# A change to a kernel

A Trainium2 kernel in raw Bass. Each change is traced through the code before it is run; then its result is given, and at the end why.

## The inputs

From the reference program:

~~~python
kernel_name = 'mk_adaln_ffn_d1_seqx_r8_1f7107'
~~~

The reference program's inputs, by name, type and shape:

~~~text
x: float32 [32, 32, 256]
itok_B_1_198: int32 [32]
L0_cond_weights: float32 [200, 32, 32]
L0_ffn_gate_w: float32 [256, 8]
L0_ffn_w1: float32 [8, 256, 1024]
L0_ffn_b1: float32 [8, 1024]
L0_ffn_w2: float32 [8, 1024, 256]
L0_ffn_b2: float32 [8, 256]
L0_ffn_wd: float32 [8, 256, 32]
L0_ffn_wu: float32 [8, 32, 256]
L0_ffn_sw1: float32 [256, 1024]
L0_ffn_sb1: float32 [1024]
L0_ffn_sw2: float32 [1024, 256]
L0_ffn_sb2: float32 [256]
L0_ffn_swd: float32 [256, 32]
L0_ffn_swu: float32 [32, 256]
~~~

## The kernel

This version passes the check below. Parts that the changes do not touch are left out, as marked.

~~~python
from contextlib import ExitStack
import concourse.bass as bass
from concourse import mybir
F32 = mybir.dt.float32
F32R = mybir.dt.float32r
BF16 = mybir.dt.bfloat16
I32 = mybir.dt.int32
U32 = mybir.dt.uint32
ALU = mybir.AluOpType
ACT = mybir.ActivationFunctionType
AX_X = mybir.AxisListType.X
P = 128
B, C, D = 32, 32, 256
T = B * C
NT = T // P
SPT = P // C
E, K = 8, 2
H = 4 * D
RANK = 32
CAP = int(T * 1.25 / E)
SLOTS = K * CAP
SHARED_SCALE = 0.2
KD = D // P
NF = H // P
HT = NF + 1
HALF = T // 2
HTILES = HALF // P
ROW = D + 4
VALUES = 3
ST = (SLOTS + P - 1) // P
ST_ROWS = [min(P, SLOTS - s * P) for s in range(ST)]
CHUNKS = 4
LATE_LO = 1
FC = H // CHUNKS
FT = NF // CHUNKS
FEW = 2 * P + P // 4
STEP = P // 8
COUNT_AT = 4
ROWS_FROM = E // 2
STEPS_AT = (2, 4)
SIZES = [FEW - STEP * sum(r >= s for s in STEPS_AT) for r in range(E)]
WARM_UP = 7
ACT_DIAG = 1
PAST_END = float(1 << 20)
N_BIAS1, N_SBIAS1 = E * NF, NF
N_BIAS = N_BIAS1 + N_SBIAS1
LOW = 3 * RANK
def build(nc, x, itok, cond_w, gate_w, w1, b1, w2, b2, wd, wu, sw1, sb1, sw2, sb2, swd, swu, out, slot_rows, cond_rows):
    with ExitStack() as ctx:
        def sb(name, shape, dt=F32):
            return ctx.enter_context(nc.sbuf_tensor(name, shape, dt))
        def bank(name):
            return ctx.enter_context(nc.psum_tensor(name, [P, 512], F32))
        def sem(name):
            return ctx.enter_context(nc.semaphore(name))
        hid_ps = [bank(f"hid_ps{i}") for i in range(3)]
        y_ps = [bank(f"y_ps{i}") for i in range(2)]
        turn_ps = [bank(f"turn_ps{i}") for i in range(2)]
        row_ps = bank("row_ps")
        ident = sb("ident", [P, P])
        before = sb("before", [P, P], BF16)
        ones = sb("ones", [P, P], BF16)
        rank_of = sb("rank_of", [P, NT, E])
        used = sb("used", [P, K, E])
        used_by = sb("used_by", [P, E])
        count16 = sb("count16", [P, K, E])
        tie = sb("tie", [P, E])
        is_more = sb("is_more", [P, E, E])
        rank_at = sb("rank_at", [P, E])
        has_rank = sb("has_rank", [P, E, E])
        order = sb("order", [P, E], I32)
        row_of = sb("row_of", [P, E, E])
        col_of = sb("col_of", [P, E, E])
        steps_down = sb("steps_down", [P, 2, E])
        rank_tok = sb("rank_tok", [P, NT, K])
        bias_s = sb("bias_s", [P, E, NF])
        most_used = sb("most_used", [P, 1], I32)
        used_raw = sb("used_raw", [P, K, E])
        place_number = sb("place_number", [P, P])
        tile_number = sb("tile_number", [P, NT, K, ST])
        spare_row = sb("spare_row", [P, E, ST])
        itok_col = sb("itok_col", [B, 1], I32)
# ... lines 83 to 107 left out
        bias_rows = sb("bias_rows", [P, P])
        bias_t = sb("bias_t", [P, N_BIAS])
        less_high = sb("less_high", [P, 1])
        empty_row = sb("empty_row", [P, D])
        x_in = sb("x_in", [P, NT, D])
        cond_g = sb("cond_g", [B, C * C])
        cond_diag = sb("cond_diag", [P, NT, P])
        token_row = sb("token_row", [P, NT, D])
        base = sb("base", [P, NT, D])
# ... lines 117 to 126 left out
        y_row = sb("y_row", [P, ST, D])
        w1_raw = sb("w1_raw", [P, KD, H])
        wd_raw = sb("wd_raw", [P, KD, RANK])
        w2_raw = sb("w2_raw", [P, NF, D])
        wu_raw = sb("wu_raw", [P, D])
        w1_h = [sb(f"w1_h{i}", [P, KD, H], F32R) for i in range(2)]
        w1_l = [sb(f"w1_l{i}", [P, KD, H], F32R) for i in range(2)]
        wd_h = [sb(f"wd_h{i}", [P, KD, 3, RANK], F32R) for i in range(2)]
        wd_l = [sb(f"wd_l{i}", [P, KD, 3, RANK], F32R) for i in range(2)]
        w2_h = [sb(f"w2_h{i}", [P, NF, D], F32R) for i in range(2)]
        w2_l = [sb(f"w2_l{i}", [P, NF, D], F32R) for i in range(2)]
        wu_s = [sb(f"wu_s{i}", [P, D], F32R) for i in range(2)]
        gelu_f = sb("gelu_f", [P, 3, HALF])
        scores = gelu_f[0:2 * E, :, :].rearrange("p r n -> p (r n)")[:, 0:T]
        cond_t = gelu_f[0:C, :, :].rearrange("p r n -> p (r n)")[:, 0:C * B]
        hid_h = sb("hid_h", [P, NF, HALF], F32R)
        hid_l = sb("hid_l", [P, NF, HALF], F32R)
        low_s = sb("low_s", [P, HALF], F32R)
        itok_in = sem("itok_in")
        x_loaded = [sem(f"x_loaded{h}") for h in range(2)]
        gate_in = sem("gate_in")
        biases_in = sem("biases_in")
        w1_in = sem("w1_in")
        wd_in = sem("wd_in")
        w2_in = sem("w2_in")
        wu_in = sem("wu_in")
        cond_in = sem("cond_in")
        w1b_in = sem("w1b_in")
        slots_in = [sem(f"slots_in{i}") for i in range(2)]
        x_rows_out = [sem(f"x_rows_out{h}") for h in range(2)]
        spare_out = sem("spare_out")
        base_out = sem("base_out")
        combined = sem("combined")
        consts = sem("consts")
        ident_made = sem("ident_made")
        empty_made = sem("empty_made")
        diag_zero = sem("diag_zero")
        cond_turned = sem("cond_turned")
        diag_dve = sem("diag_dve")
        diag_act = sem("diag_act")
        xct_made = sem("xct_made")
        xct_hi = sem("xct_hi")
        xct_lo = sem("xct_lo")
        rows_made = sem("rows_made")
        rows_copied = sem("rows_copied")
        rows_zero = sem("rows_zero")
        low_ready = sem("low_ready")
        gate_hi = sem("gate_hi")
        gate_lo = sem("gate_lo")
        logits_made = sem("logits_made")
        scores_made = sem("scores_made")
        scores_copied = sem("scores_copied")
        bias_turned = sem("bias_turned")
        bias_ready = sem("bias_ready")
        route = sem("route")
        centred = sem("centred")
        expd_made = sem("expd_made")
        chosen_made = sem("chosen_made")
        pos_made = sem("pos_made")
        places_known = sem("places_known")
        ranking = sem("ranking")
        used_copied = sem("used_copied")
        order_known = sem("order_known")
        rank_ready = sem("rank_ready")
        bias_picked = sem("bias_picked")
        bias_sorted = sem("bias_sorted")
        keyed_made = sem("keyed_made")
        at_place_made = sem("at_place_made")
        map_made = sem("map_made")
        used_known = sem("used_known")
        w1_hi = sem("w1_hi")
        w1_lo = sem("w1_lo")
        wd_hi = sem("wd_hi")
        wd_lo = sem("wd_lo")
        w2_hi = sem("w2_hi")
        w2_lo = sem("w2_lo")
        wu_hi = sem("wu_hi")
        wu_lo = sem("wu_lo")
        hid_made = sem("hid_made")
        hid_gelu = sem("hid_gelu")
        hid_split = sem("hid_split")
        y_made = sem("y_made")
        base_done = sem("base_done")
        y_copied = sem("y_copied")
        y_turned = sem("y_turned")
        y_weighted = sem("y_weighted")
        slots_turned = sem("slots_turned")
        slots_hi = sem("slots_hi")
        slots_lo = sem("slots_lo")
        side_math = sem("side_math")
        slots_sided = sem("slots_sided")
        x_v = x.rearrange("b c f -> (b c) f").rearrange("(t p) f -> p t f", p=P)
        out_v = out[0:T, :].rearrange("(t p) f -> p t f", p=P)
        spare_v = out[T:T + SLOTS, :].rearrange("(p j) f -> p j f", p=64)
        cond_v = cond_w.rearrange("s c d -> s (c d)")
        cond_dc = cond_g[:, :].rearrange("b (c d) -> b d c", c=C)
        diag_v = cond_t.rearrange("c (d t g) -> c g t d", d=C, g=SPT)
        sw1_v = sw1.rearrange("(k p) f -> p k f", p=P)
        x_rows = slot_rows.rearrange("a b -> (a b)")[0:T * D].rearrange("(t f) -> t f", f=D)
        x_rows_v = x_rows.rearrange("(t p) f -> p t f", p=P)
        w1_v = w1.rearrange("e (k p) f -> e p k f", p=P)
        w2_v = w2.rearrange("e (t p) f -> e p t f", p=P)
        wd_v = wd.rearrange("e (k p) r -> e p k r", p=P)
        def hid_count(u, j):
            return u * HT + (j + 1)
        def hid_before(v):
            return v * HT
        def hid_ring(u):
            return hid_ps + [row_ps, y_ps[1], turn_ps[1]] if u == 0 else hid_ps
        def hid_bank(u, j):
            return hid_ring(u)[j % len(hid_ring(u))]
        rows_bank = [y_ps[0], y_ps[1], row_ps]
        rows_tiles = [ST - 1] + list(range(ST - 1))
        TURNED_AT = 2
        def y_before(v):
            return 2 * HTILES + sum(KD if e < ROWS_FROM else ST for e in range(v - 2))
        block = ctx.enter_context(nc.Block())
        @block.sync
        def _(sp):
            at_rank = {}
            def load_first(v):
                if v == 1:
                    sp.wait_ge(order_known, 1)
                at_rank[v] = sp.value_load(order[0:1, v - 1:v], min_val=0, max_val=E - 1)
                e = at_rank[v]
                sp.wait_ge(w1_lo, v * CHUNKS)
                sp.dma_start(w1_raw[:, :, :], w1_v[e]).then_inc(w1_in, 16)
                sp.wait_ge(wd_lo, v)
                sp.dma_start(wd_raw[:, :, :], wd_v[e]).then_inc(wd_in, 16)
                sp.wait_ge(wu_lo, v)
                for g in range(3):
                    sp.dma_start(wu_raw[g * RANK:(g + 1) * RANK, :], wu[e]).then_inc(wu_in, 16)
                sp.dma_start(wu_raw[LOW:LOW + 2, :], b2[e].partition_broadcast(2)).then_inc(wu_in, 16)
            def load_second(v):
                sp.wait_ge(w2_lo, v * CHUNKS)
                sp.dma_start(w2_raw[:, :, :], w2_v[at_rank[v]]).then_inc(w2_in, 16)
            sp.dma_start(itok_col[:, :], itok.rearrange("(b a) -> b a", a=1)).then_inc(itok_in, 16)
            sp.dma_start(x_in[:, 0:HTILES, :], x_v[:, 0:HTILES, :]).then_inc(x_loaded[0], 16)
            sp.dma_start(gate_raw[:, :, :], gate_w.rearrange("(k p) e -> p k e", p=P)).then_inc(gate_in, 16)
            sp.dma_start(wd_raw[:, :, :], swd.rearrange("(k p) r -> p k r", p=P)).then_inc(wd_in, 16)
            sp.wait_ge(cond_in, 16)
            sp.dma_start(x_in[:, HTILES:NT, :], x_v[:, HTILES:NT, :]).then_inc(x_loaded[1], 16)
            sp.dma_start(w1_raw[:, :, H // 2:H], sw1_v[:, :, H // 2:H]).then_inc(w1b_in, 16)
            sp.dma_start(w2_raw[:, :, :], sw2.rearrange("(t p) f -> p t f", p=P)).then_inc(w2_in, 16)
            for g in range(3):
                sp.dma_start(wu_raw[g * RANK:(g + 1) * RANK, :], swu).then_inc(wu_in, 16)
            sp.wait_ge(rows_zero, 1)
            sp.dma_start(wu_raw[LOW:LOW + 2, :], sb2.partition_broadcast(2)).then_inc(wu_in, 16)
            for h in range(2):
                sp.wait_ge(rows_copied, (h + 1) * NT // 4)
                half = slice(h * HTILES, (h + 1) * HTILES)
                sp.dma_start(x_rows_v[:, half, :], token_row[:, half, :]).then_inc(x_rows_out[h], 16)
            load_first(1)
            load_second(1)
            sp.wait_ge(empty_made, 1)
            sp.dma_start(spare_v, empty_row[0:64, :].unsqueeze(1).to_broadcast([64, SLOTS // 64, D])).then_inc(spare_out, 16)
            for h in range(2):
                sp.wait_ge(base_done, (h + 1) * HTILES)
                sp.dma_start(out_v[:, h * HTILES:(h + 1) * HTILES, :],
                             base[:, h * HTILES:(h + 1) * HTILES, :]).then_inc(base_out, 16)
                if h == 0:
                    load_first(2)
                    load_second(2)
            for e in range(2, E):
                load_first(e + 1)
                load_second(e + 1)
            sp.wait_ge(spare_out, 16)
            sp.wait_ge(base_out, 32)
            sp.wait_ge(combined, 16 * ST * E)
        @block.gpsimd
        def _(pool):
# ... lines 298 to 303 left out
            pool.indirect_dma_start(
                out=cond_g[:, :], out_offset=None, in_=cond_v,
                in_offset=bass.IndirectOffsetOnAxis(ap=itok_col[:, 0:1].bitcast(U32), axis=0)).then_inc(cond_in, 16)
            pool.memset(empty_row[:, :], 0.0).then_inc(empty_made, 1)
            pool.iota(rank_of[:, :, :], pattern=[[0, NT], [-1, E]], base=E, channel_multiplier=0,
# ... lines 309 to 320 left out
            for i in range(2):
                pool.memset(slot_in[i][:, ST - 1, :], 0.0).then_inc(consts, 1)
            pool.iota(row_of[:, :, :], pattern=[[1, E], [0, E]], base=0, channel_multiplier=0,
                      allow_small_or_imprecise_dtypes=True).then_inc(consts, 1)
            pool.iota(col_of[:, :, :], pattern=[[0, E], [1, E]], base=0, channel_multiplier=0,
                      allow_small_or_imprecise_dtypes=True).then_inc(consts, 1)
            def wd_hi_part(v, par):
                if v >= 2:
                    pool.wait_ge(hid_made, hid_before(v))
                pool.wait_ge(wd_in, 16 * (v + 1))
                pool.tensor_copy(wd_h[par][:, :, :, :], wd_raw[:, :, :].unsqueeze(2).to_broadcast(
                    [P, KD, 3, RANK])).then_inc(wd_hi, 1)
            def wu_hi_part(v, par):
                if v >= 2:
                    pool.wait_ge(y_made, y_before(v))
                pool.wait_ge(wu_in, 64 * (v + 1))
                pool.tensor_copy(wu_s[par][:, :], wu_raw[:, :]).then_inc(wu_hi, 1)
            def gather(e, par):
                if e >= 2:
                    pool.wait_ge(slots_turned, (e - 1) * KD)
                for s in range(ST):
                    n = ST_ROWS[s]
                    pool.indirect_dma_start(
                        out=slot_in[par][0:n, s, :], out_offset=None, in_=x_rows,
                        in_offset=bass.IndirectOffsetOnAxis(ap=slot_src[0:n, e, s:s + 1].bitcast(U32),
                                                            axis=0)).then_inc(slots_in[par], 16)
            def combine(e, par):
                pool.wait_ge(y_weighted, e * ST + 1)
                if e > 0:
                    pool.wait_ge(combined, e * (16 * ST))
                for i, s in enumerate(rows_tiles if e >= ROWS_FROM else range(ST)):
                    n = ST_ROWS[s]
                    if i > 0:
                        pool.wait_ge(y_weighted, e * ST + i + 1)
                    pool.indirect_dma_start(
                        out=out, out_offset=bass.IndirectOffsetOnAxis(ap=slot_tok[0:n, e, s:s + 1].bitcast(U32), axis=0),
                        in_=y_row[0:n, s, :], in_offset=None,
                        compute_op=ALU.add).then_inc(combined, 16)
            wd_hi_part(0, 0)
            wu_hi_part(0, 0)
            ranks = [0]
            def rank(ins):
                ranks[0] += 1
                ins.then_inc(ranking, 1)
                pool.wait_ge(ranking, ranks[0])
            def rank_experts():
                pool.wait_ge(used_copied, 1)
                pool.wait_ge(consts, 11)
                rank(pool.tensor_scalar(count16[:, :, :], used_raw[:, :, :], float(CAP), float(E), ALU.min, ALU.mult))
                rank(pool.tensor_tensor(tie[:, :], count16[:, 0, :], count16[:, 1, :], ALU.add))
                rank(pool.tensor_tensor(tie[:, :], tie[:, :], col_of[:, 0, :], ALU.subtract))
                rank(pool.tensor_tensor(is_more[:, :, :], tie[:, :].unsqueeze(1).to_broadcast([P, E, E]),
                                        tie[:, :].unsqueeze(2).to_broadcast([P, E, E]), ALU.subtract))
                rank(pool.tensor_scalar(is_more[:, :, :], is_more[:, :, :], 0.0, None, ALU.is_gt))
                rank(pool.tensor_tensor(is_more[:, :, 0:4], is_more[:, :, 0:4], is_more[:, :, 4:8], ALU.add))
                rank(pool.tensor_tensor(is_more[:, :, 0:2], is_more[:, :, 0:2], is_more[:, :, 2:4], ALU.add))
                rank(pool.tensor_tensor(rank_at[:, :], is_more[:, :, 0], is_more[:, :, 1], ALU.add))
                rank(pool.tensor_tensor(has_rank[:, :, :], rank_at[:, :].unsqueeze(1).to_broadcast([P, E, E]),
                                        row_of[:, :, :], ALU.subtract))
                rank(pool.tensor_scalar(has_rank[:, :, :], has_rank[:, :, :], 0.0, None, ALU.is_equal))
                rank(pool.tensor_tensor(is_more[:, :, :], has_rank[:, :, :], col_of[:, :, :], ALU.mult))
                rank(pool.tensor_tensor(is_more[:, :, 0:4], is_more[:, :, 0:4], is_more[:, :, 4:8], ALU.add))
                rank(pool.tensor_tensor(is_more[:, :, 0:2], is_more[:, :, 0:2], is_more[:, :, 2:4], ALU.add))
                rank(pool.tensor_tensor(tie[:, :], is_more[:, :, 0], is_more[:, :, 1], ALU.add))
                pool.tensor_copy(order[:, :], tie[:, :]).then_inc(order_known, 1)
                for i, s in enumerate(STEPS_AT):
                    ins = pool.tensor_scalar(steps_down[:, i, :], rank_at[:, :], float(s), float(STEP), ALU.is_ge, ALU.mult)
                ins.then_inc(rank_ready, 1)
            rank_experts()
            pool.wait_ge(places_known, 1)
            for k in range(K):
                for t in range(NT):
                    pool.tensor_scalar(at_place[:, t, k, :], place_number[:, :], place_of[:, t, k:k + 1], None,
                                       ALU.is_equal).then_inc(at_place_made, 1)
            wd_hi_part(1, 1)
            wu_hi_part(1, 1)
            pool.wait_ge(slots_sided, 1)
            for h in range(2):
                pool.wait_ge(x_rows_out[h], 16)
            gather(0, 0)
            gather(1, 1)
            def period(e, par, split=True):
                if split and e + 2 < E:
                    gather(e + 2, par)
                if split:
                    wd_hi_part(e + 2, par)
                    wu_hi_part(e + 2, par)
                if e == 1:
                    pool.wait_ge(base_out, 32)
                    pool.wait_ge(spare_out, 16)
                if e > 0:
                    combine(e - 1, 1 - par)
            for e in range(E - 1):
                period(e, e % 2)
            period(7, 1, split=False)
            combine(7, 1)
        @block.scalar
        def _(act):
            act.dma_start(w1_raw[:, :, 0:H // 2], sw1_v[:, :, 0:H // 2]).then_inc(w1_in, 16)
            act.dma_start(bias_rows[0:N_BIAS1, :], b1.rearrange("e (t p) -> (e t) p", p=P)).then_inc(biases_in, 16)
            act.dma_start(bias_rows[N_BIAS1:N_BIAS1 + N_SBIAS1, :],
                          sb1.rearrange("(t p) -> t p", p=P)).then_inc(biases_in, 16)
            def w1_chunk(v, par, c):
                if c == 0:
                    act.wait_ge(w1_in, 16 * (v + 1))
                act.activation(w1_h[par][:, :, c * FC:(c + 1) * FC], w1_raw[:, :, c * FC:(c + 1) * FC],
                               ACT.Copy).then_inc(w1_hi, 1)
            def w2_chunk(v, par, c):
                if c == 0:
                    act.wait_ge(w2_in, 16 * (v + 1))
                    if v >= 2:
                        act.wait_ge(y_made, y_before(v))
                act.activation(w2_h[par][:, c * FT:(c + 1) * FT, :], w2_raw[:, c * FT:(c + 1) * FT, :],
                               ACT.Copy).then_inc(w2_hi, 1)
            act.wait_ge(gate_in, 16)
            act.activation(gate2[:, :, 0:E], gate_raw[:, :, :], ACT.Copy).then_inc(gate_hi, 1)
            for c in range(CHUNKS // 2):
                w1_chunk(0, 0, c)
            act.wait_ge(diag_zero, 1)
            act.wait_ge(cond_turned, 1)
            for g in range(SPT - ACT_DIAG, SPT):
                rows = slice(g * C, (g + 1) * C)
                act.activation(cond_diag[rows, :, rows], diag_v[:, g, :, :], ACT.Copy).then_inc(diag_act, 1)
            act.wait_ge(bias_turned, 1)
            act.activation(bias_t[:, :], row_ps[:, 0:N_BIAS], ACT.Copy).then_inc(bias_ready, 1)
            def xct_hi_half(h):
                for k in range(KD):
                    act.wait_ge(xct_made, h * KD + k + 1)
                    src = hid_ps[k] if h == 0 else turn_ps[k]
                    act.activation(xct_h[:, k, h * HALF:(h + 1) * HALF], src[:, :], ACT.Copy).then_inc(xct_hi, 1)
            row_banks = [y_ps[0], y_ps[1], row_ps, hid_ps[2]]
            def copy_rows(b):
                act.wait_ge(rows_made, b + 1)
                act.activation(token_row[:, 2 * b:2 * b + 2, :],
                               row_banks[b][:, :].rearrange("p (t f) -> p t f", t=2), ACT.Copy).then_inc(rows_copied, 1)
            xct_hi_half(0)
            act.wait_ge(w1b_in, 16)
            w1_chunk(0, 0, CHUNKS // 2)
            xct_hi_half(1)
            w1_chunk(0, 0, CHUNKS // 2 + 1)
            copy_rows(0)
            w2_chunk(0, 0, 0)
            copy_rows(1)
            w2_chunk(0, 0, 1)
            copy_rows(2)
            copy_rows(3)
            for c in range(CHUNKS // 2, CHUNKS):
                w2_chunk(0, 0, c)
            act.wait_ge(centred, 1)
            act.activation(expd[:, :, :], logits[:, :, :], ACT.Exp).then_inc(expd_made, 1)
            def gelu_tile(u, j, n, bias):
                act.wait_ge(hid_made, hid_count(u, j))
                if u == 0 and j < 3:
                    pass
                else:
                    act.wait_ge(hid_split, hid_count(u, j) - 3)
                src = hid_bank(u, j)
                if j == 0:
                    act.activation(gelu_f[2 * RANK:3 * RANK, 0, 0:n], src[2 * RANK:3 * RANK, 0:n], ACT.Gelu)
                    act.activation(low_s[0:LOW, 0:n], src[0:LOW, 0:n], ACT.Gelu).then_inc(hid_gelu, 1)
                else:
                    act.activation(gelu_f[:, j % 3, 0:n], src[:, 0:n], ACT.Gelu, bias=bias(j - 1))
                    act.activation(hid_h[:, j - 1, 0:n], src[:, 0:n], ACT.Gelu, bias=bias(j - 1)).then_inc(hid_gelu, 1)
            def slots_hi_part():
                for k in range(KD):
                    act.activation(xs_h[:, k, :], turn_ps[k][:, 0:SLOTS], ACT.Copy).then_inc(slots_hi, 1)
            shared_bias = lambda f: bias_t[:, N_BIAS1 + f:N_BIAS1 + f + 1]
            for j in range(HT):
                gelu_tile(0, j, HALF, shared_bias)
                if j == COUNT_AT:
                    act.wait_ge(pos_made, 1)
                    act.activation(used_raw[:, :, :], turn_ps[0][:, NT * K * E:(NT + 1) * K * E].rearrange(
                        "p (k e) -> p k e", k=K), ACT.Copy).then_inc(used_copied, 1)
            for c in range(CHUNKS):
                w1_chunk(1, 1, c)
# ... lines 496 to 502 left out
            def period(e, par, split=True):
# ... lines 504 to 513 left out
                for m in range(KD if e < ROWS_FROM else 0):
                    act.wait_ge(y_made, 2 * HTILES + (e * KD + (m + 1)))
                    act.activation(y_t[:, m, :], y_ps[m][:, 0:SLOTS], ACT.Copy).then_inc(y_copied, 1)
            period(0, 0)
            for e in range(1, E - 1):
# ... lines 519 to 521 left out
        def _(dve):
            dve.memset(wu_raw[LOW:P, :], 0.0).then_inc(rows_zero, 1)
            dve.memset(cond_diag[:, :, :], 0.0).then_inc(diag_zero, 1)
            dve.memset(less_high[:, :], 0.0)
            dve.memset(low_s[LOW:P, :].bitcast(F32), 0.0).then_inc(low_ready, 1)
            dve.wait_ge(low_ready, 1)
            dve.memset(less_high[RANK:2 * RANK, :], -1.0)
            dve.memset(less_high[LOW:LOW + 1, :], -1.0)
            dve.memset(low_s[LOW:LOW + 2, :].bitcast(F32), 1.0).then_inc(low_ready, 1)
            dve.wait_ge(gate_in, 16)
            dve.wait_ge(gate_hi, 1)
            dve.tensor_tensor(gate2[:, :, E:2 * E], gate_raw[:, :, :], gate2[:, :, 0:E].bitcast(F32),
                              ALU.subtract).then_inc(gate_lo, 1)
            def w1_chunk(c, par, v):
                dve.wait_ge(w1_hi, v * CHUNKS + c + 1)
                cols = slice(c * FC, (c + 1) * FC)
                dve.tensor_tensor(w1_l[par][:, :, cols], w1_raw[:, :, cols], w1_h[par][:, :, cols].bitcast(F32),
                                  ALU.subtract).then_inc(w1_lo, 1)
            def w2_chunk(c, par, v):
                dve.wait_ge(w2_hi, v * CHUNKS + c + 1)
                rows = slice(c * FT, (c + 1) * FT)
                dve.tensor_tensor(w2_l[par][:, rows, :], w2_raw[:, rows, :], w2_h[par][:, rows, :].bitcast(F32),
                                  ALU.subtract).then_inc(w2_lo, 1)
            def wd_part(par, v):
                dve.wait_ge(wd_hi, v + 1)
                dve.tensor_tensor(wd_l[par][:, :, :, :], wd_raw[:, :, :].unsqueeze(2).to_broadcast([P, KD, 3, RANK]),
                                  wd_h[par][:, :, :, :].bitcast(F32), ALU.subtract).then_inc(wd_lo, 1)
            def wu_part(par, v):
                dve.wait_ge(wu_hi, v + 1)
                dve.wait_ge(low_ready, 2)
                dve.scalar_tensor_tensor(out=wu_s[par][:, :], in0=wu_s[par][:, :].bitcast(F32), scalar=less_high[:, 0:1],
                                         in1=wu_raw[:, :], op0=ALU.mult, op1=ALU.add).then_inc(wu_lo, 1)
            def split_tile(u, j, n):
                dve.wait_ge(hid_gelu, hid_count(u, j))
                if j == 0:
                    lo = slice(2 * RANK, 3 * RANK)
                    dve.tensor_tensor(low_s[lo, 0:n], gelu_f[lo, 0, 0:n], low_s[lo, 0:n].bitcast(F32),
                                      ALU.subtract).then_inc(hid_split, 1)
                else:
                    dve.tensor_tensor(hid_l[:, j - 1, 0:n], gelu_f[:, j % 3, 0:n], hid_h[:, j - 1, 0:n].bitcast(F32),
                                      ALU.subtract).then_inc(hid_split, 1)
            dve.wait_ge(cond_in, 16)
            dve.transpose(cond_t, cond_dc).then_inc(cond_turned, 1)
            dve.wait_ge(cond_turned, 1)
            for g in range(SPT - ACT_DIAG):
                rows = slice(g * C, (g + 1) * C)
                dve.tensor_copy(cond_diag[rows, :, rows], diag_v[:, g, :, :]).then_inc(diag_dve, 1)
            for c in range(CHUNKS // 2):
                w1_chunk(c, 0, 0)
            wd_part(0, 0)
            def xct_lo_half(h):
                for k in range(KD):
                    dve.wait_ge(xct_hi, h * KD + k + 1)
                    src = hid_ps[k] if h == 0 else turn_ps[k]
                    cols = slice(h * HALF, (h + 1) * HALF)
                    dve.tensor_tensor(xct_l[:, k, cols], src[:, :], xct_h[:, k, cols].bitcast(F32),
                                      ALU.subtract).then_inc(xct_lo, 1)
            def copy_scores(h):
                dve.wait_ge(scores_made, h + 1)
                dve.tensor_copy(scores[:, h * HALF:(h + 1) * HALF], hid_ps[h][0:2 * E, :]).then_inc(scores_copied, 1)
            xct_lo_half(0)
            w1_chunk(CHUNKS // 2, 0, 0)
            xct_lo_half(1)
            copy_scores(0)
            w1_chunk(CHUNKS // 2 + 1, 0, 0)
            copy_scores(1)
            for c in range(CHUNKS // 2):
                w2_chunk(c, 0, 0)
            steps = [0]
            def step(ins):
                steps[0] += 1
                ins.then_inc(route, 1)
                dve.wait_ge(route, steps[0])
            def over_e(ap):
                return ap.unsqueeze(2).to_broadcast([P, NT, E])
            dve.wait_ge(logits_made, 1)
            step(dve.tensor_reduce(logits[:, :, :], turn_ps[0][:, 0:NT * 2 * E].rearrange(
                "p (t part e) -> p t e part", t=NT, part=2), AX_X, ALU.add))
            step(dve.tensor_reduce(top[:, :], logits[:, :, :], AX_X, ALU.max))
            dve.tensor_tensor(logits[:, :, :], logits[:, :, :], over_e(top[:, :]), ALU.subtract).then_inc(centred, 1)
            def choose(k):
                if k == 0:
                    dve.wait_ge(expd_made, 1)
                    step(dve.tensor_reduce(denom[:, :], expd[:, :, :], AX_X, ALU.add))
                    step(dve.reciprocal(denom[:, :], denom[:, :]))
                    dve.wait_ge(consts, 11)
                else:
                    step(dve.scalar_tensor_tensor(out=expd[:, :, :], in0=chosen[:, :, 0, :], scalar=-4.0,
                                                  in1=expd[:, :, :], op0=ALU.mult, op1=ALU.add))
# ... lines 611 to 616 left out
            def make_values():
                dve.engine_nop().then_inc(chosen_made, 1)
                step(dve.tensor_copy(values[:, :, :, 1].bitcast(F32R), weight[:, :, :]))
                step(dve.tensor_tensor(values[:, :, :, 2], weight[:, :, :], values[:, :, :, 1], ALU.subtract))
# ... lines 621 to 652 left out
            def value_tokens():
                for k in range(K):
                    dve.tensor_tensor(key_values[k],
                                      keyed[:, :, k, :, :].rearrange("p t e s -> p t (e s)").unsqueeze(2).to_broadcast(
                                          [P, NT, VALUES, E * ST]),
                                      values[:, :, k, :].unsqueeze(3).to_broadcast([P, NT, VALUES, E * ST]),
                                      ALU.mult).then_inc(keyed_made, 1)
                step(dve.tensor_tensor(used_by[:, :], used[:, 0, :], used[:, 1, :], ALU.add))
                for i in range(len(STEPS_AT)):
                    step(dve.tensor_tensor(used_by[:, :], used_by[:, :], steps_down[:, i, :], ALU.add))
                dve.tensor_reduce(most_used[:, :], used_by[:, :], AX_X, ALU.max).then_inc(used_known, 1)
            def sort_biases():
                picks = y_t[:, :, :].rearrange("p k n -> p (k n)")[:, 0:E * NF * E].rearrange("p (r f e) -> p r f e", r=E, f=NF)
                dve.tensor_tensor(picks, bias_t[:, 0:N_BIAS1].rearrange("p (e f) -> p f e", e=E).unsqueeze(1).to_broadcast(
                    [P, E, NF, E]), has_rank[:, :, :].unsqueeze(2).to_broadcast([P, E, NF, E]), ALU.mult).then_inc(bias_picked, 1)
                dve.wait_ge(bias_picked, 1)
                dve.tensor_reduce(bias_s[:, :, :], picks, AX_X, ALU.add).then_inc(bias_sorted, 1)
# ... lines 670 to 682 left out
            def shared_row(t):
                dve.wait_ge(y_made, t + 1)
                dve.scalar_tensor_tensor(out=base[:, t, :], in0=y_ps[t % 2][:, 0:D], scalar=SHARED_SCALE,
                                         in1=x_in[:, t, :], op0=ALU.mult, op1=ALU.add).then_inc(base_done, 1)
            def slots_lo_part(e):
                for k in range(KD):
                    dve.wait_ge(slots_hi, e * KD + (k + 1))
                    dve.tensor_tensor(xs_l[:, k, :], turn_ps[k][:, 0:SLOTS], xs_h[:, k, :].bitcast(F32),
                                      ALU.subtract).then_inc(slots_lo, 1)
            def weigh_rows(e, par):
                if e > 0:
                    dve.wait_ge(combined, e * (16 * ST))
                dve.wait_ge(slots_sided, 1)
                for s in range(ST):
                    n = ST_ROWS[s]
                    dve.wait_ge(y_turned, e * ST + (1 if s == 0 else ST))
                    src = y_ps[0][0:n, 0:D] if s == 0 else row_ps[0:n, (s - 1) * D:s * D]
                    dve.tensor_scalar(y_row[0:n, s, :], src, slot_w[0:n, e, s:s + 1], None,
                                      ALU.mult).then_inc(y_weighted, 1)
            def weigh_made(e):
                dve.wait_ge(combined, e * (16 * ST))
                dve.wait_ge(slots_sided, 1)
                for i, s in enumerate(rows_tiles):
                    n = ST_ROWS[s]
                    dve.wait_ge(y_made, y_before(e + 2) + (i + 1))
                    dve.tensor_scalar(y_row[0:n, s, :], rows_bank[s][0:n, 0:D], slot_w[0:n, e, s:s + 1], None,
                                      ALU.mult).then_inc(y_weighted, 1)
# ... lines 710 to 730 left out
            for j in range(HT):
# ... lines 732 to 734 left out
                if j == 6:
                    wd_part(1, 1)
                    wu_part(1, 1)
            for t in range(HTILES, NT):
# ... lines 739 to 747 left out
            w2_chunk(3, 1, 1)
            def period(e, par, rows=True, split=True):
                if e == E - 1:
                    weigh_made(e - 1)
                for j in range(HT):
                    split_tile(e + 2, j, SLOTS)
                    if rows and j == 3 and e < E - 1:
                        if e - 1 < ROWS_FROM:
                            weigh_rows(e - 1, 1 - par)
                        else:
                            weigh_made(e - 1)
                    if rows and 2 <= j < LATE_LO + 2 and e < E - 1:
                        w2_chunk(CHUNKS - LATE_LO - 2 + j, 1 - par, e + 1)
                    if e == E - 1 and 1 <= j <= CHUNKS:
                        w2_chunk(j - 1, 1 - par, e + 1)
                if split:
                    for c in range(CHUNKS):
                        w1_chunk(c, par, e + 2)
                        if c == 1:
                            wd_part(par, e + 2)
                            wu_part(par, e + 2)
                            slots_lo_part(e + 1)
                    for c in range(CHUNKS - LATE_LO if e + 2 < E else 0):
                        w2_chunk(c, par, e + 2)
            period(0, 0, rows=False)
            for e in range(1, E - 1):
                period(e, e % 2)
            period(7, 1, split=False)
            weigh_made(7)
        @block.tensor
        def _(pe):
            def three(out_ap, l_h, l_l, r_h, r_l, start, stop):
                pe.matmul(out_ap, l_h, r_h, start=start, stop=False)
                pe.matmul(out_ap, l_h, r_l, start=False, stop=False)
                return pe.matmul(out_ap, l_l, r_h, start=False, stop=stop)
            pe.wait_ge(consts, 1)
            with pe.Fori(0, WARM_UP) as _:
                for _ in range(16):
                    pe.matmul(y_ps[0][:, 0:P], ones[:, :], ones[:, :], start=True, stop=True)
            pe.wait_ge(ident_made, 2)
            pe.wait_ge(biases_in, 32)
            pe.transpose(row_ps[:, 0:N_BIAS], bias_rows[0:N_BIAS, :], ident[0:N_BIAS, 0:N_BIAS]).then_inc(bias_turned, 1)
            for h in range(2):
                pe.wait_ge(diag_dve, SPT - ACT_DIAG)
                pe.wait_ge(diag_act, ACT_DIAG)
                pe.wait_ge(x_loaded[h], 16)
                for k in range(KD):
                    dst = hid_ps[k] if h == 0 else turn_ps[k]
                    for t in range(HTILES):
                        ins = pe.matmul(dst[:, t * P:(t + 1) * P], x_in[:, h * HTILES + t, k * P:(k + 1) * P],
                                        cond_diag[:, h * HTILES + t, :], start=True, stop=True)
                    ins.then_inc(xct_made, 1)
            def make_rows(b):
                for t in (2 * b, 2 * b + 1):
                    ins = pe.matmul(row_banks[b][:, (t % 2) * D:(t % 2 + 1) * D], cond_diag[:, t, :], x_in[:, t, :],
                                    start=True, stop=True)
                ins.then_inc(rows_made, 1)
            def score(h):
                pe.wait_ge(gate_lo, 1)
                pe.wait_ge(xct_lo, (h + 1) * KD)
                cols = slice(h * HALF, (h + 1) * HALF)
                for k in range(KD):
                    pe.matmul(hid_ps[h][0:2 * E, :], gate2[:, k, :], xct_h[:, k, cols], start=(k == 0), stop=False)
                    ins = pe.matmul(hid_ps[h][0:2 * E, :], gate2[:, k, :], xct_l[:, k, cols], start=False,
                                    stop=(k == KD - 1))
                ins.then_inc(scores_made, 1)
            def gate_tokens():
                pe.wait_ge(scores_copied, 2)
                for t in range(NT):
                    ins = pe.transpose(turn_ps[0][:, t * 2 * E:(t + 1) * 2 * E], scores[:, t * P:(t + 1) * P],
                                       ident[0:2 * E, 0:2 * E])
                ins.then_inc(logits_made, 1)
            pe.wait_ge(bias_ready, 1)
            row_banks = [y_ps[0], y_ps[1], row_ps, hid_ps[2]]
            score(0)
            make_rows(0)
            score(1)
            make_rows(1)
            make_rows(2)
            gate_tokens()
            make_rows(3)
            def count_before():
                pe.wait_ge(chosen_made, 1)
                flat = chosen[:, :, :, :].rearrange("p t k e -> p (t k e)")
                w = K * E
                for s in range(NT, 0, -1):
                    pe.matmul(turn_ps[0][:, s * w:(NT + 1) * w], ones[:, :], flat[:, 0:(NT + 1 - s) * w],
                              start=(s == NT), stop=False, skip_group_check=True)
                ins = pe.matmul(turn_ps[0][:, 0:NT * w], before[:, :], flat, start=False, stop=True,
                                skip_group_check=True)
                ins.then_inc(pos_made, 1)
            def hidden(u, j, par, v, x_h, x_l, cols, n):
                if j > 0 and (j - 1) % FT == 0:
                    pe.wait_ge(w1_lo, v * CHUNKS + ((j - 1) // FT + 1))
                if j == 0:
                    pe.wait_ge(wd_lo, v + 1)
                if u > 0 or j >= len(hid_ring(0)):
                    pe.wait_ge(hid_gelu, hid_count(u, j) - len(hid_ring(u)))
                m = 3 * RANK if j == 0 else P
                dst = hid_bank(u, j)[0:m, 0:n]
# ... lines 848 to 854 left out
            def shared_out(h, t):
# ... lines 856 to 864 left out
                dst = y_ps[n % 2][:, 0:D]
                cols = slice(t * P, (t + 1) * P)
                pe.matmul(dst, low_s[:, cols], wu_s[0][:, :], start=True, stop=False)
                for f in range(NF):
# ... lines 869 to 873 left out
            def expert_out(e, m, par, size):
# ... lines 875 to 882 left out
                dst = y_ps[m][:, 0:size]
                cols = slice(m * P, (m + 1) * P)
                pe.wait_ge(hid_split, hid_count(e + 2, 0))
                pe.matmul(dst, wu_s[par][:, cols], low_s[:, 0:size], start=True, stop=False)
# ... lines 887 to 892 left out
            def rows_out(e, par, size):
# ... lines 894 to 902 left out
                for s in tiles:
                    n = min(P, size - s * P)
                    dst = rows_bank[s][0:n, 0:D]
                    cols = slice(s * P, s * P + n)
                    pe.matmul(dst, low_s[:, cols], wu_s[par][:, :], start=True, stop=False)
                    for f in range(NF):
# ... lines 909 to 913 left out
            def turn_slots(e, par, tiles):
                pe.wait_ge(slots_in[par], (e // 2 + 1) * 16 * ST)
                if e == 0:
                    pe.wait_ge(consts, 11)
                    pe.wait_ge(slots_sided, 1)
                else:
                    pe.wait_ge(slots_lo, e * KD)
                for k in range(KD):
                    for s in range(tiles):
                        ins = pe.transpose(turn_ps[k][:, s * P:(s + 1) * P], slot_in[par][:, s, k * P:(k + 1) * P],
                                           ident[:, :])
                    ins.then_inc(slots_turned, 1)
            def turn_results(e):
# ... lines 927 to 929 left out
                for m in range(KD):
                    if m > 0:
                        pe.wait_ge(y_copied, e * KD + (m + 1))
                    for s in range(ST):
                        n = ST_ROWS[s]
                        dst = (y_ps[0][0:n, m * P:(m + 1) * P] if s == 0
                               else row_ps[0:n, (s - 1) * D + m * P:(s - 1) * D + (m + 1) * P])
                        ins = pe.transpose(dst, y_t[:, m, s * P:s * P + n], ident[:, :])
                        if m == KD - 1:
                            ins.then_inc(y_turned, 1)
            def map_slots():
                pe.wait_ge(keyed_made, K)
                for k in range(K):
                    for t in range(NT):
                        pe.wait_ge(at_place_made, k * NT + t + 1)
                        ins = pe.matmul(turn_ps[1][:, 0:VALUES * E * ST], at_place[:, t, k, :],
                                        key_values[k][:, t, :, :].rearrange("p v g -> p (v g)"),
                                        start=(k == 0 and t == 0), stop=(k == K - 1 and t == NT - 1))
                ins.then_inc(map_made, 1)
            for h in range(2):
                cols = slice(h * HALF, (h + 1) * HALF)
                for j in range(HT):
                    if h == 0 and j < 2:
# ... lines 953 to 964 left out
            def experts(sizes):
                for e, size in enumerate(sizes):
                    other = (e + 1) % 2
                    pe.wait_ge(slots_lo, (e + 1) * KD)
                    for j in range(HT):
                        hidden(e + 2, j, other, e + 1, xs_h, xs_l, slice(0, size), size)
                        if 0 < e <= ROWS_FROM and j == TURNED_AT:
                            turn_results(e - 1)
# ... lines 973 to 985 left out
_INS = ["x", "itok_B_1_198", "L0_cond_weights", "L0_ffn_gate_w", "L0_ffn_w1", "L0_ffn_b1", "L0_ffn_w2", "L0_ffn_b2",
        "L0_ffn_wd", "L0_ffn_wu", "L0_ffn_sw1", "L0_ffn_sb1", "L0_ffn_sw2", "L0_ffn_sb2", "L0_ffn_swd", "L0_ffn_swu"]
def kernel(**inputs):
# ... lines 989 to 993 left out
    for name in _INS:
        a = np.ascontiguousarray(inputs[name])
        arrays[f"in_{name}"] = a
        args.append(nc.dram_tensor(f"in_{name}", a.shape, mybir.dt.from_np(a.dtype), kind="ExternalInput").ap())
    out = nc.dram_tensor("out_rows", (T + SLOTS, D), F32, kind="ExternalOutput").ap()
    slot_rows = nc.dram_tensor("slot_rows", (E * SLOTS, ROW), F32, kind="Internal").ap()
    cond_rows = nc.dram_tensor("cond_rows", (B, C * C), F32, kind="Internal").ap()
    build(nc, *args, out, slot_rows, cond_rows)
    r = run_bass_kernel_spmd(nc, [arrays], core_ids=[0])
    return r.results[0]["out_rows"][0:T].reshape(B, C, D)
~~~

## The check

Each version is built for the chip and then run in the instruction-level simulator with its race detector on. The run must end, and the outputs must be finite and agree with the reference within bounds. A version can fail by a data race, a semaphore race, a deadlock, NaN or inf, wrong values, a read of memory that it has not written, or a refusal by the build. The simulator fills memory that was never written with NaN and refuses most reads of bytes that still belong to an earlier tile.

## Change 1, to the kernel above

~~~diff
--- before.py
+++ after.py
@@ -40,7 +40,7 @@
 STEPS_AT = (2, 4)
 SIZES = [FEW - STEP * sum(r >= s for s in STEPS_AT) for r in range(E)]
 WARM_UP = 7
-ACT_DIAG = 1
+ON_DVE, ON_ACT, ON_POOL = ((1, 0), (1, 1), (0, 0)), ((0, 3), (0, 2), (1, 3)), ((0, 1), (1, 2))
 PAST_END = float(1 << 20)
 N_BIAS1, N_SBIAS1 = E * NF, NF
 N_BIAS = N_BIAS1 + N_SBIAS1
@@ -164,6 +164,7 @@
         cond_turned = sem("cond_turned")
         diag_dve = sem("diag_dve")
         diag_act = sem("diag_act")
+        diag_pool = sem("diag_pool")
         xct_made = sem("xct_made")
         xct_hi = sem("xct_hi")
         xct_lo = sem("xct_lo")
@@ -229,6 +230,9 @@
         wd_v = wd.rearrange("e (k p) r -> e p k r", p=P)
         def hid_count(u, j):
             return u * HT + (j + 1)
+        def diag_part(half, g):
+            d = slice(half * (C // 2), (half + 1) * (C // 2))
+            return cond_diag[g * C:(g + 1) * C, :, g * C + d.start:g * C + d.stop], diag_v[:, g, :, d]
         def hid_before(v):
             return v * HT
         def hid_ring(u):
@@ -357,6 +361,12 @@
                         in_=y_row[0:n, s, :], in_offset=None,
                         compute_op=ALU.add).then_inc(combined, 16)
             wd_hi_part(0, 0)
+            pool.wait_ge(wd_hi, 1)
+            pool.wait_ge(diag_zero, 1)
+            for i, (half, g) in enumerate(ON_POOL):
+                pool.wait_ge(cond_turned, half + 1)
+                pool.tensor_copy(*diag_part(half, g)).then_inc(diag_pool, 1)
+                pool.wait_ge(diag_pool, i + 1)
             wu_hi_part(0, 0)
             ranks = [0]
             def rank(ins):
@@ -416,7 +426,6 @@
             combine(7, 1)
         @block.scalar
         def _(act):
-            act.dma_start(w1_raw[:, :, 0:H // 2], sw1_v[:, :, 0:H // 2]).then_inc(w1_in, 16)
             act.dma_start(bias_rows[0:N_BIAS1, :], b1.rearrange("e (t p) -> (e t) p", p=P)).then_inc(biases_in, 16)
             act.dma_start(bias_rows[N_BIAS1:N_BIAS1 + N_SBIAS1, :],
                           sb1.rearrange("(t p) -> t p", p=P)).then_inc(biases_in, 16)
@@ -432,17 +441,18 @@
                         act.wait_ge(y_made, y_before(v))
                 act.activation(w2_h[par][:, c * FT:(c + 1) * FT, :], w2_raw[:, c * FT:(c + 1) * FT, :],
                                ACT.Copy).then_inc(w2_hi, 1)
+            act.wait_ge(cond_in, 16)
+            act.dma_start(w1_raw[:, :, 0:H // 2], sw1_v[:, :, 0:H // 2]).then_inc(w1_in, 16)
             act.wait_ge(gate_in, 16)
             act.activation(gate2[:, :, 0:E], gate_raw[:, :, :], ACT.Copy).then_inc(gate_hi, 1)
+            act.wait_ge(diag_zero, 1)
+            for half, g in ON_ACT:
+                act.wait_ge(cond_turned, half + 1)
+                act.activation(*diag_part(half, g), ACT.Copy).then_inc(diag_act, 1)
+            act.wait_ge(bias_turned, 1)
+            act.activation(bias_t[:, :], row_ps[:, 0:N_BIAS], ACT.Copy).then_inc(bias_ready, 1)
             for c in range(CHUNKS // 2):
                 w1_chunk(0, 0, c)
-            act.wait_ge(diag_zero, 1)
-            act.wait_ge(cond_turned, 1)
-            for g in range(SPT - ACT_DIAG, SPT):
-                rows = slice(g * C, (g + 1) * C)
-                act.activation(cond_diag[rows, :, rows], diag_v[:, g, :, :], ACT.Copy).then_inc(diag_act, 1)
-            act.wait_ge(bias_turned, 1)
-            act.activation(bias_t[:, :], row_ps[:, 0:N_BIAS], ACT.Copy).then_inc(bias_ready, 1)
             def xct_hi_half(h):
                 for k in range(KD):
                     act.wait_ge(xct_made, h * KD + k + 1)
@@ -561,14 +571,15 @@
                     dve.tensor_tensor(hid_l[:, j - 1, 0:n], gelu_f[:, j % 3, 0:n], hid_h[:, j - 1, 0:n].bitcast(F32),
                                       ALU.subtract).then_inc(hid_split, 1)
             dve.wait_ge(cond_in, 16)
-            dve.transpose(cond_t, cond_dc).then_inc(cond_turned, 1)
-            dve.wait_ge(cond_turned, 1)
-            for g in range(SPT - ACT_DIAG):
-                rows = slice(g * C, (g + 1) * C)
-                dve.tensor_copy(cond_diag[rows, :, rows], diag_v[:, g, :, :]).then_inc(diag_dve, 1)
+            for half in range(2):
+                d = slice(half * (C // 2), (half + 1) * (C // 2))
+                dve.transpose(cond_t[:, d.start * B:d.stop * B], cond_dc[:, d, :]).then_inc(cond_turned, 1)
+            dve.wait_ge(cond_turned, 2)
+            for half, g in ON_DVE:
+                dve.tensor_copy(*diag_part(half, g)).then_inc(diag_dve, 1)
+            wd_part(0, 0)
             for c in range(CHUNKS // 2):
                 w1_chunk(c, 0, 0)
-            wd_part(0, 0)
             def xct_lo_half(h):
                 for k in range(KD):
                     dve.wait_ge(xct_hi, h * KD + k + 1)
@@ -788,8 +799,9 @@
             pe.wait_ge(biases_in, 32)
             pe.transpose(row_ps[:, 0:N_BIAS], bias_rows[0:N_BIAS, :], ident[0:N_BIAS, 0:N_BIAS]).then_inc(bias_turned, 1)
             for h in range(2):
-                pe.wait_ge(diag_dve, SPT - ACT_DIAG)
-                pe.wait_ge(diag_act, ACT_DIAG)
+                pe.wait_ge(diag_dve, len(ON_DVE))
+                pe.wait_ge(diag_act, len(ON_ACT))
+                pe.wait_ge(diag_pool, len(ON_POOL))
                 pe.wait_ge(x_loaded[h], 16)
                 for k in range(KD):
                     dst = hid_ps[k] if h == 0 else turn_ps[k]
~~~

### Trace

1. The hunks in order.
- Constants: `ACT_DIAG` goes. `ON_DVE`, `ON_ACT`, `ON_POOL` list (half, g) pairs.
- A new semaphore `diag_pool`.
- A new helper `diag_part(half, g)`, returning a view of `cond_diag` and one of `diag_v` (inside `gelu_f`).
- Pool: after `wd_hi_part(0, 0)`, waits on `wd_hi` and `diag_zero`, then two copies into `cond_diag`.
- Scalar: the `w1_raw` first-half DMA moves behind `cond_in`; the diagonal copies and `bias_t` move ahead of `w1_chunk(0, 0, 0..1)`.
- Vector: one transpose becomes two of 16 d each; three copies; `wd_part(0, 0)` moves ahead of two `w1_chunk` calls.
- Tensor: waits become `diag_dve` 3, `diag_act` 3, `diag_pool` 2.

2. Coverage. SPT = 128 // 32 = 4, so eight (half, g) pieces are needed. Vector has (1,0), (1,1), (0,0); Scalar (0,3), (0,2), (1,3); Pool (0,1), (1,2). For g = 0: halves 1 and 0 on Vector. For g = 1: Vector 1, Pool 0. For g = 2: Scalar 0, Pool 1. For g = 3: Scalar 0 and 1. Each piece appears once. Together they equal the old four full blocks.

3. Shapes of `diag_part`. C // 2 = 16. For (1, 2): d = 16..32, destination `cond_diag[64:96, :, 80:96]`, shape [32, 8, 16]; source `diag_v[:, 2, :, 16:32]`. `cond_t` is [32, 1024], index d*32 + t*4 + g, so the source is [32, 8 at step 4, 16 at step 32], offset 16*32 + 2 = 514. The largest index is 514 + 28 + 480 = 1022, inside 1024. For (0, 1): `cond_diag[32:64, :, 32:48]`, offset 1. Shapes match, and partitions come only from dim 0.

4. The split transpose. Half 0 writes `cond_t[:, 0:512]` from `cond_dc[:, 0:16, :]`; half 1 writes 512:1024 from d 16..32. Each d is one 32x32 block, b by c turned to c by b, landing at d*32. 16 blocks fill 512 columns. The values match those of the single transpose.

5. Does each copy wait for the half it reads? (0, g) reads d 0..15, columns 0..511, written by the first transpose; (1, g) reads only the second's. Scalar waits 1, 1, 2; Pool 1, 2; Vector waits 2 before any copy. Both increments come from Vector, whose queue is strict FIFO in the Trainium skill's PSUM page, so count 1 is the first transpose. Increments ride on the producing instructions, which is the completion signal required.

6. Is the zero memset ordered before the copies? `dve.memset(cond_diag[:, :, :], 0.0).then_inc(diag_zero, 1)`; Scalar and Pool both wait `diag_zero` 1. Vector's own copies follow `dve.wait_ge(cond_turned, 2)`, met by a later Vector instruction's completion, so the memset has finished too. Closed on all three engines.

7. Do concurrent writers overlap? On partitions 32..63, Pool writes columns 32..47 of each t and Vector 48..63. On 64..95, Scalar writes 64..79 and Pool 80..95. The boxes interleave across t, but the bytes are disjoint. Could the detector compare only outer ranges? The kernel's two unordered DMAs into `w1_raw[:, :, 0:H // 2]` and `w1_raw[:, :, H // 2:H]` interleave the same way over k and pass, so strided column splits are told apart.

8. Reads and reuse. Tensor reads `cond_diag` only after `diag_dve` 3, `diag_act` 3, `diag_pool` 2; the counts equal the tuple lengths. `make_rows` comes later on the same engine. `cond_t` shares bytes with `scores` (gelu_f[0:16]). Could `copy_scores(0)` overwrite it while Pool still reads? `copy_scores` waits `scores_made`, which follows `score`, behind the matmuls that waited `diag_pool` 2. Later gelu writes come after the routing chain begins. The new reader is fenced by the new wait.

9. Pool operands. The copies are fp32 SBUF to SBUF with start partitions 0 in and 32 or 64 out; no PSUM. The GPSIMD page says core k owns its 16 partitions, and warns that consecutive Pool instructions are no barrier between cores. Do these read bytes from an earlier Pool instruction? Their source was written by Vector and waited for. Each copy is also followed by `pool.wait_ge(diag_pool, i + 1)`, and `pool.wait_ge(wd_hi, 1)` precedes. Whether a Pool copy may start its output in another quadrant than its input the Trainium skill does not say; this remains a small doubt, with no printed line against it.

10. Deadlock trace. SP issues itok, x half, gate, swd, then waits `cond_in`. Pool's gather needs the itok load and gives `cond_in`; its unseen preamble is untouched. Scalar issues two bias DMAs, waits `cond_in` 16, issues the w1 DMA, waits `gate_in`, makes `gate_hi`. Vector memsets, waits `gate_in` and `gate_hi`, makes `gate_lo`, waits `cond_in`, transposes. Scalar's `diag_zero` is already given. Pool's `wd_in` 16 comes from SP's fourth DMA, ahead of SP's wait. `cond_turned` depends on nothing Pool does after the gather. No cycle so far.

11. Scalar next waits `bias_turned` before `w1_chunk`. Tensor's transpose needs `consts`, `ident_made` and `biases_in` 32, the last from Scalar's own earlier DMAs. No printed Pool line after its new copies increments `ident_made`. Tensor needs no `w1_hi` there. `bias_ready` still precedes Tensor's later use of `row_ps`. Closes.

12. Vector's moved `wd_part(0, 0)` waits `wd_hi` 1, made by Pool before its own wait on `cond_turned`. Vector has already issued its transposes. Then `w1_chunk` waits `w1_hi` 1 and 2, which Scalar makes after bias. Does anyone use `wd_lo` as proof of w1 chunks? `hidden` waits `w1_lo` separately for j > 0, and `load_first` waits `w1_lo` and `wd_lo` separately. Counts per semaphore are unchanged. Some of `hidden` and of the shared loop is left out, and is not guessed at.

13. The moved DMA. `w1_raw` first half gets `w1_in` 16, which `w1_chunk(0, 0, 0)` waits for; the second half has `w1b_in`. The first reload by SP needs `w1_lo` 4. No access to `w1_raw` precedes the moved DMA. `wu_hi_part(0, 0)` is merely later; `wu_part` waits `wu_hi`.

14. Weighing. No fault is found on any schedule traced. The riskiest new access is Pool's read of `cond_t` with its write into `cond_diag`; `cond_turned` half + 1 and `diag_zero` close its start, `pe.wait_ge(diag_pool, len(ON_POOL))` its end. Residual risk lies in a builder rule on Pool partitions. The forecast is that the version passes.

Verdict before the run: it passes the check (chance of passing: 88 in 100).

### Result

The version passed the check.

## Why change 1 passed

A near version failed with a data race:

~~~text
RaceCondition: Serialization hazard (Pool instruction with Q7 core 2 writing SBUF partitions 32-47 then Pool instruction with Q7 core 0 writing SBUF partitions 32-47): the earlier instruction is Pool instruction #21 and engine Pool is only synchronized with Pool instructions through #11 when the current instruction issues; two Q7 cores both reading, or both writing, the same 16 SBUF partitions at the same time can corrupt data and hang the Pool engine (seen on trn2 hardware). Make the Pool engine wait for the earlier instruction's completion before it issues the current one.
Earlier instruction:
[cut]
~~~

From that version to this one:

~~~diff
--- before.py
+++ after.py
@@ -362,8 +362,10 @@
                         compute_op=ALU.add).then_inc(combined, 16)
             wd_hi_part(0, 0)
+            pool.wait_ge(wd_hi, 1)
             pool.wait_ge(diag_zero, 1)
-            for half, g in ON_POOL:
+            for i, (half, g) in enumerate(ON_POOL):
                 pool.wait_ge(cond_turned, half + 1)
                 pool.tensor_copy(*diag_part(half, g)).then_inc(diag_pool, 1)
+                pool.wait_ge(diag_pool, i + 1)
             wu_hi_part(0, 0)
             ranks = [0]
~~~

The place most likely to break is the new Pool copies, because their outputs start at partitions 32 and 64 while the neighbouring Pool instructions start at 0. The Q7 cores are counted from an operand's start partition, so core 0 of the (0, 1) copy writes `cond_diag` partitions 32-47. In the preceding full-width `wd_hi_part(0, 0)` copy, core 2 writes 32-47. The rule comes from the message: two cores both reading, or both writing, the same 16 partitions at the same time can corrupt data and hang the engine. It names partitions, not bytes, and the outputs here are different tensors.

The near version lacks `pool.wait_ge(wd_hi, 1)`. Its message names core 2, then core 0, on partitions 32-47, with instruction #21 earlier, which is likely the `wd_hi` copy. The waits on `diag_zero` and `cond_turned` are met by Vector instructions that do not wait for the `wd_hi` copy, and the message puts Pool's synchronization at #11 only.

The added `pool.wait_ge(diag_pool, i + 1)` covers the other side. `wu_hi_part(0, 0)` starts at 0, so its cores 2 and 4 write 32-47 and 64-79, where core 0 of each diagonal copy wrote. That second clash is not run. The two diagonal copies do not clash with each other: their writes are on 32-63 and 64-95, and both read partitions 0-31 with the same cores.

On a chip. No chip run of this version is shown, and a pass in the simulator leaves that open.

The trace in hindsight. The forecast was right, but the reason was only partly reached. Step 9 noted both added waits but did not name the hazard they close. Step 9 is false where it applies "core k owns its 16 partitions" to these copies: with start 32, core 0 writes 32-47 and core 1 48-63. Its test, "read bytes from an earlier Pool instruction", misses a hazard between two writers of different bytes.

Step 14 names Pool's read of `cond_t` with its write into `cond_diag`, but is false where it says that `cond_turned` half + 1 and `diag_zero` "close its start" and Tensor's wait on `diag_pool` "its end". The near version has all three waits and failed; the write beside full-width Pool copies is closed by the waits on `wd_hi` and `diag_pool` on Pool itself.

The pass settles step 9's builder doubt about differing start partitions, and step 7's about interleaved column writes, for this check. Steps 10, 11 and 12 leaned partly on left-out lines.

To carry over. When a Pool instruction is added whose operand starts at a partition other than 0, count its cores from that start and compare them with the Pool instructions before and after it. Where different cores both read, or both write, the same 16 partitions, look for a wait on Pool from which the earlier Pool instruction's completion follows, or an explicit drain.
